# A change to a kernel

A Trainium2 kernel in raw Bass. Each change is traced through the code before it is run; then its result is given, and at the end why.

## The inputs

From the reference program:

~~~python
kernel_name = 'mk_perceiver_d1_seqx_r4_199f71'
~~~

The reference program's inputs, by name, type and shape:

~~~text
x: float32 [32, 64, 512]
ctx_2048: float32 [32, 256, 512]
mask_BxS2_bk0: bool [32, 256]
L0_attn_wq_a_w: float32 [384, 512]
L0_attn_wq_a_b: float32 [384]
L0_attn_q_norm_w: float32 [384]
L0_attn_wq_b_w: float32 [3072, 384]
L0_attn_wq_b_b: float32 [3072]
L0_attn_wkv_a_w: float32 [192, 512]
L0_attn_wkv_a_b: float32 [192]
L0_attn_kv_norm_w: float32 [128]
L0_attn_wkv_b_w: float32 [4096, 128]
L0_attn_wo_w: float32 [512, 2048]
L0_attn_wo_b: float32 [512]
L0_ffn_gate_w: float32 [512, 8]
L0_ffn_up_w: float32 [512, 2048]
L0_ffn_down_w: float32 [2048, 512]
L0_ffn_expert_weight: float32 [512, 512]
L0_ffn_ln_gamma: float32 [512]
L0_ffn_ln_beta: float32 [512]
~~~

## The kernel

This version passes the check below. Parts that the changes do not touch are left out, as marked.

~~~python
from contextlib import ExitStack
import concourse.bass as bass
from concourse import mybir
F32 = mybir.dt.float32
F32R = mybir.dt.float32r
BF16 = mybir.dt.bfloat16
U8 = mybir.dt.uint8
U16 = mybir.dt.uint16
ALU = mybir.AluOpType
ACT = mybir.ActivationFunctionType
AX_X = mybir.AxisListType.X
P = 128
BATCH, SEQ, HID, CTX = 32, 64, 512, 256
TOK = BATCH * SEQ
PAIRS = TOK // P
KH = HID // P
HEADS, QLR, KVLR, NOPE, ROPE, VD = 16, 384, 128, 128, 64, 128
KQ = QLR // P
QKD = NOPE + ROPE
ZW = QLR + KVLR + ROPE
# ... lines 21 to 30 left out
def bcast_rows(ap, rows=P):
    return ap.rearrange("(a d) -> a d", a=1).broadcast_to([rows, ap.shape[0]])
# ... lines 33 to 38 left out
def room(shape, dt=F32):
    n = BYTES[dt]
    for d in shape[1:]:
        n *= d
    return -(-n // 32) * 32
class Area:
    def __init__(self, nc, stage, at, end):
        self.nc, self.stage, self.at, self.end = nc, stage, at, end
    def __call__(self, name, shape, dt=F32):
        t = self.nc.alloc_sbuf_tensor_at(self.stage + "_" + name, shape, dt, offset=self.at)
        self.at += room(shape, dt)
        assert self.at <= self.end, (name, self.at, self.end)
        return t
    def pair(self, name, shape):
        return self(name + "_hi", shape, F32R), self(name + "_lo", shape, F32R)
WQ_COLS = HEADS * QKD
RAW_A, RAW_B = 2 * HEADS * P + KQ * WQ_COLS + 6 * HID, 10 * HID
OVER_X = 10
class Memory:
    def __init__(self, nc):
        def at(name, shape, offset, dt=F32):
            return nc.alloc_sbuf_tensor_at("m_" + name, shape, dt, offset=offset)
# ... lines 61 to 67 stand in the diff
        self.causal = kept("causal", [P, SEQ])
        self.q_bias, self.rope_bias = kept("q_bias", [P, HEADS]), kept("rope_bias", [P, HP])
        self.neg_half, self.eps = kept("neg_half", [P, 4]), kept("eps", [P, 4])
        tile = room([P, HID])
        half = room([P, HEADS * P])
        wq, wvo = room([P, KQ, WQ_COLS]), room([P, HEADS, HID])
        self.raw = at("raw", [P, RAW_A + RAW_B], base)
        self.keys_raw = self.raw[:, 0:HEADS * P].rearrange("p (h c) -> p h c", h=HEADS)
        self.values_raw = self.raw[:, HEADS * P:2 * HEADS * P].rearrange("p (h c) -> p h c", h=HEADS)
# ... lines 77 to 83 stand in the diff
        self.wvo_lo = at("wvo_lo", [P, HEADS, HID], base + 2 * half + wq, F32R)
        tail = base + 2 * half + wq + wvo
        self.x_tiles = tail - OVER_X * tile
        ctx = tail + (PAIRS - OVER_X) * tile
        self.loads = Area(nc, "m", tail, ctx)
        self.contexts = Area(nc, "x", ctx, ctx + 8 * KH * tile)
        self.rest = Area(nc, "x", ctx + 8 * KH * tile, end)
        self.wq_hi = at("wq_hi", [P, KQ, WQ_COLS], ctx, F32R)
# ... lines 92 to 97 stand in the diff
            return (over(name + "_hi", shape, hi, F32R), over(name + "_raw", shape, lo), over(name + "_lo", shape, lo, F32R))
        self.up = weight("up", [P, KH, INTER], ctx, base + 2 * half)
        self.down = weight("down", [P, KI, HID], ctx + wq, base + 2 * half + wq)
        up = room([P, KH, INTER])
        quad, part, z_in = 4 * tile, KH // 2 * room([P, 4 * P]), room([P, 4, ZW + ROPE])
        self.x2 = [over("x2_0", [P, 4, HID], tail), over("x2_1", [P, 4, HID], a)]
        self.xn = over("xn", [P, HID], tail + z_in)
        ex = room([P, KH, NEXP + HID])
        ex_at = a + quad
        self.ex = weight("ex", [P, KH, NEXP + HID], ex_at, ex_at + ex)
        self.h = over("h", [P, 2, 512], low)
        start, slots = ex_at + 2 * ex, 6 * tile
        self.hT = ([over(f"hT_hi{n}", [P, 4 * P], start + n * tile, F32R) for n in range(6)],
                   [over(f"hT_lo{n}", [P, 4 * P], base + n * tile, F32R) for n in range(6)])
        self.y = [over("y0", [P, HID], tail + quad), over("y1", [P, HID], base + slots),
                  over("y2", [P, HID], low + 2 * tile), over("y3", [P, HID], base + slots + tile)]
# ... lines 114 to 127 stand in the diff
            ctx.enter_context(nc.psum_tensor("b_" + n, [P, 512], F32))
            for n in "turn0 free score prob turn1 read z0 z1".split())
        self.ring = [self.turn0, self.free, self.score, self.prob]
def stage_x(nc, ctx, A, scratch, mem, banks, w):
    sb, pair = mem.rest, mem.rest.pair
    x_all = nc.alloc_sbuf_tensor_at("x_x_all", [P, PAIRS, HID], F32, offset=mem.x_tiles)
    RING = 4
# ... lines 135 to 138 left out
    w_raw = nc.alloc_sbuf_tensor_at("x_w_raw", [P, KH, ZW], F32, offset=sb.at)
# ... lines 140 to 156 left out
    stats = [sb("stats0", [P, 6]), sb("stats1", [P, 6])]
# ... lines 158 to 170 left out
    s = {n: ctx.enter_context(nc.semaphore("x_" + n)) for n in (
# ... lines 172 to 174 left out
        "stats0 var0 eps0 rstd0 shift0 norm0 turned0 xT0 stats1 var1 eps1 rstd1 shift1 norm1 turned1 xT1_hi xT1_lo "
        "scored maxed exped inverted validated p_turned pT "
        "read x1_done z_made z_biased squared q_var q_rstd q_scaled z_parts z_kv z_rope").split()}
# ... lines 178 to 183 left out
    ZH = ZW // 2
    def has(p):
        return 0 <= p < PAIRS
    def slots(slot):
# ... lines 188 to 194 left out
    def sync(sp):
# ... lines 196 to 255 left out
        slots(slot)
        return dict(store_z=store_z, store_x1=store_x1)
    def gpsimd(pool):
# ... lines 259 to 264 left out
        g.affine_select(out=ident[:], in_=ident[:], compare_op=ALU.not_equal, fill=1.0, base=0,
# ... lines 266 to 305 left out
        slots(slot)
        return dict(latent_rstd=latent_rstd, rstd_of=rstd_of, rotate=rotate)
    def scalar(act):
        a = nc.scalar
        flat = "p k n -> p (k n)"
        def norm(k, p, dst, src):
            act.wait_ge(s[f"shift{k}"], p + 1)
            act.wait_ge(s[f"turned{k}"], p)
            a.activation(dst[:], src, ACT.Identity, scale=rstd[k][:], bias=shift[k][:]).then_inc(s[f"norm{k}"], 1)
        def turned0(p):
            act.wait_ge(s["turned0"], p + 1)
            act.wait_ge(s["scored"], p)
            a.copy(xnT0[:].rearrange(flat), b_turn0[:]).then_inc(s["xT0"], 1)
        def turned1_hi(p, par):
# ... lines 320 to 322 left out
            a.copy(xnT1[par][0][:].rearrange(flat), b_turn1[:]).then_inc(s["xT1_hi"], 1)
# ... lines 324 to 328 left out
        def turned_probs(p):
            act.wait_ge(s["p_turned"], p + 1)
            act.wait_ge(s["read"], p)
            a.copy(pT[:].rearrange(flat), b_prob[:, 0:CTX]).then_inc(s["pT"], 1)
# ... lines 333 to 338 left out
        def scale_q(p, par):
            act.wait_ge(s["q_rstd"], p + 1)
            act.wait_ge(s[f"z_stored{par}"], 8 * (p - par))
            a.activation(zbuf[:, par, 0:QLR], zb[:, par, 0:QLR], ACT.Copy, scale=q_rstd[:, 0:1]).then_inc(s["q_scaled"], 1)
# ... lines 343 to 362 left out
        slots(slot)
        return dict(turned_probs=turned_probs, turned1_hi=turned1_hi, squares=squares, scale_q=scale_q,
                    norm1=lambda p: norm(1, p, xn1, x_all[:, p]))
    def vector(dve):
# ... lines 367 to 369 left out
        def split(lo, src, hi, done):
            v.tensor_tensor(lo, src, hi.bitcast(F32), ALU.subtract).then_inc(done, 1)
        def var(k, p, src):
            n = count(dve, held, p + 1)
            v.bn_stats(stats[k][:], src).then_inc(s[f"stats{k}"], 1)
            dve.wait_ge(s["x_loaded0"], 16)
            dve.wait_ge(s[f"shift{k}"], p)
            dve.wait_ge(s[f"stats{k}"], n)
            v.bn_aggr(mean_var[k][:], stats[k][:]).then_inc(s[f"var{k}"], 1)
# ... lines 379 to 386 left out
        def latent_var(p):
            dve.wait_ge(s["q_rstd"], p)
            dve.wait_ge(s["squared"], 2 * (p + 1))
            for n, width in enumerate((QLR, KVLR)):
                v.tensor_scalar(q_var[:, n:n + 1], ssq[:, n:n + 1], 1.0 / width, 1e-6, ALU.mult, ALU.add).then_inc(s["q_var"], 1)
# ... lines 392 to 396 left out
        def turned1_lo(p, par):
# ... lines 398 to 400 left out
            split(xnT1[par][1][:].rearrange(flat), b_turn1[:], xnT1[par][0][:].rearrange(flat), s["xT1_lo"])
# ... lines 402 to 419 left out
        def bias(p, par):
            for n in range(2):
# ... lines 422 to 427 left out
                cols = slice(ZH * n, ZH * n + ZH)
                v.tensor_tensor(zb[:, par, cols], b_z[n][:, 0:ZH], qkv_b[:, cols], ALU.add).then_inc(s["z_biased"], 1)
        def slot(p, par):
# ... lines 431 to 446 left out
            if p == 2:
                dve.wait_ge(s["w_hi"], 1)
                split(w_lo[:].rearrange(flat), w_raw[:].rearrange(flat), w_hi[:].rearrange(flat), s["w_lo"])
# ... lines 450 to 453 left out
        slots(slot)
        return dict(turned1_lo=turned1_lo, latent_var=latent_var, residual=residual,
                    latent_kv=latent_kv, bias=bias)
    def tensor(pe):
# ... lines 458 to 470 left out
        def project(p, par):
# ... lines 472 to 475 left out
            for n in range(2):
                pe.wait_ge(s["z_biased"], 2 * p)
                cols = slice(ZH * n, ZH * n + ZH)
                for k in range(KH):
                    mm = mm3(nc, b_z[n][:, 0:ZH], (xnT1_hi[:, k], xnT1_lo[:, k]), (w_hi[:, k, cols], w_lo[:, k, cols]),
                             k == 0, k == KH - 1)
                mm.then_inc(s["z_made"], 1)
        def score(p):
# ... lines 484 to 490 left out
            for k in range(KH):
                if p == 0 and k % 2 == 0:
                    pe.wait_ge(s[f"ctxT_first{k // 2}"], 16)
                for b in range(2):
                    rows = slice(SEQ * b, SEQ * b + SEQ)
                    mm = t.matmul(b_score[rows, 0:CTX], xnT0[:, k, rows], ctxT[:, p % RING, k, CTX * b:CTX * b + CTX],
                                  start=False, stop=k == KH - 1)
            mm.then_inc(s["scored"], 1)
        def read(p):
# ... lines 500 to 503 left out
            for c in range(chunks):
                for b in range(2):
                    rows = slice(SEQ * b, SEQ * b + SEQ)
                    mm = t.matmul(b_read[rows], pT[:, c, rows], ctx_in[:, p % RING, chunks * b + c],
                                  start=c == 0, stop=c == chunks - 1)
            mm.then_inc(s["read"], 1)
# ... lines 510 to 528 left out
        slots(slot)
        return dict(read=read, project=project, turn1=turn1)
# ... lines 531 to 538 left out
def stage_m(nc, ctx, A, scratch, mem, banks, w, x):
    NP_COLS = HEADS * NOPE
    T4 = 4
    TT = T4 * P
    GROUPS = PAIRS // T4
    HU = 4
    UNITS = HEADS // HU
    PE_COLS = HU * ROPE
    TILES = (2, 3, 0, 1)
    def sem_set(names):
        return {n: ctx.enter_context(nc.semaphore("m_" + n)) for n in names.split()}
    wq_hi, wq_lo, wvo_hi, wvo_lo = mem.wq_hi, mem.wq_lo, mem.wvo_hi, mem.wvo_lo
    q_bias, rope_bias, ident, causal = mem.q_bias, mem.rope_bias, mem.ident, mem.causal
    load, low, sb = mem.loads, mem.low, Area(nc, "m", *mem.after)
    z_in = load("z_in", [P, T4, ZW + ROPE])
    wo_b = load("wo_b", [P, HID])
    by_sin, swapped = low("by_sin", [P, TT]), low("swapped", [P, TT])
    cos, sin = low("cos", [P, SEQ]), low("sin", [P, SEQ])
    HB = T4 * HU
    mx, es, rs = low("mx", [P, HB]), low("es", [P, HB]), low("rs", [P, HB])
    x1 = sb("x1", [P, T4, HID])
    oT_lo = sb("oT_lo", [P, HU, TT], F32R)
    kv_hi, kv_lo = sb.pair("kv", [P, T4, KVLR])
    keys_all = sb("keys", [P, 2, T4, 2, SEQ])
# ... lines 563 to 565 left out
    sc, pT_hi, pT_lo, oT_hi = mem.sc, mem.pT_hi, mem.pT_lo, mem.oT_hi
    HALF = HB * SEQ // 2
    z_t = scratch["z"].rearrange("(g j p) d -> g p j d", j=T4, p=P)
    z_loaded = ctx.enter_context(nc.semaphore("m_z_loaded"))
    def load_z(sp, g):
        sp.dma_start(z_in[:, :, 0:ZW], z_t[g]).then_inc(z_loaded, 16)
        sp.dma_start(z_in[:, :, ZW:ZW + ROPE], z_t[g][:, :, QLR + KVLR:ZW]).then_inc(z_loaded, 16)
    b_q, b_s, b_w, b_r = ([banks.z0, banks.z1], [banks.turn0, banks.free], [banks.score, banks.prob], [banks.turn1, banks.read])
    b_o = [b_q, b_r]
# ... lines 575 to 581 stand in the diff
    def slots(eng, slot):
        for n in range(UNITS):
            slot(0, n, n)
        with eng.Fori(1, GROUPS - 1) as g:
            for n in range(UNITS):
                slot(g, n, g * UNITS + n)
        for n in range(UNITS - 1):
            slot(GROUPS - 1, n, UNITS * (GROUPS - 1) + n)
    def runs(g, n, lag=0):
        if not isinstance(g, int):
            return True
        u = UNITS * g + n - lag
        return 0 <= u < UNITS * GROUPS
    def has_next(g):
        return not isinstance(g, int) or g + 1 < GROUPS
    def sync(sp):
# ... lines 598 to 605 left out
        def store_x2(g):
            sp.wait_ge(s["x2_done"], T4 * UNITS * (g + 1))
            sp.dma_start(x2_t[g], x1[:]).then_inc(s["x2_stored"], 16)
        def swap(u):
            for m in range(HU // 2):
                sp.wait_ge(s["by_sin"], 2 * u + m + 1)
                sp.wait_ge(s["qpe_done"], 2 * u + m)
                for quad in range(4):
                    to, of = slice(32 * quad, 32 * quad + 32), slice(32 * (quad ^ 1), 32 * (quad ^ 1) + 32)
                    sp.dma_start(swapped[to], by_sin[of]).then_inc(s["swapped"], 16)
        def load_x1(g):
            sp.dma_start(x1[:], x1_t[g]).then_inc(s["x1_loaded"], 16)
        def slot(g, n, u, z_read):
            swap(u)
            if n == 0:
                sp.wait_ge(s["kv_lo"], g + 1)
                sp.wait_ge(s["k_turned1"], g + 1)
                if has_next(g):
# ... lines 624 to 626 left out
            if n == 1 and runs(g, n, UNITS):
# ... lines 628 to 630 left out
        def groups(z_read):
            load_x1(0)
            slots(sp, lambda g, n, u: slot(g, n, u, z_read))
        return dict(load_tables=load_tables, first_z=first_z, groups=groups, swap=swap, store_x2=store_x2)
    def gpsimd(pool):
# ... lines 636 to 638 left out
        for half in range(2):
            rows = slice(SEQ * half, SEQ * half + SEQ)
            q.affine_select(out=causal[rows], in_=causal[rows], compare_op=ALU.is_ge, fill=-BIG, base=0,
                            pattern=[[1, SEQ]], channel_multiplier=-1).then_inc(s["consts"], 1)
# ... lines 643 to 652 left out
        def norm(u):
            pool.wait_ge(s["inverted"], u + 1)
            e = sc[:].rearrange("p (n k) -> p n k", k=SEQ)
            q.tensor_tensor(e, e, rs[:].unsqueeze(2).broadcast_to([P, HB, SEQ]), ALU.mult).then_inc(s["normed"], 1)
        def slot(g, n, u):
            if runs(g, n, 1):
# ... lines 659 to 662 left out
        def groups():
            pool.wait_ge(s["tables"], 48)
            slots(pool, slot)
        return dict(groups=groups, rope_add=rope_add, norm=norm)
    def scalar(act):
        a = nc.scalar
        def latent(g, j):
            act.wait_ge(s["zq_turned"], T4 * g + j + 1)
            act.wait_ge(s["q_made"], 4 * UNITS * g)
            act.wait_ge(s["rope_made"], 2 * UNITS * g)
            a.copy(zT_hi[:, :, P * j:P * j + P],
                   b_r[j % 2][:, 0:KQ * P].rearrange("p (k n) -> p k n", k=KQ)).then_inc(s["zq_hi"], 1)
        def keys(g, half, bank):
            act.wait_ge(s[f"k_turned{half}"], g + 1)
            act.wait_ge(s["scored"], UNITS * g)
            a.copy(keys_all[:, :, 2 * half:2 * half + 2].rearrange("p x j b k -> p x (j b k)"),
# ... lines 679 to 685 stand in the diff
            act.wait_ge(s["scored"], u)
            a.activation(qT[:, h], b_q[h % 2][:], ACT.Identity,
                         bias=q_bias[:, HU * n + h:HU * n + h + 1]).then_inc(s["q_done"], 1)
# ... lines 689 to 700 stand in the diff
        def exp(u):
            for half in range(2):
                act.wait_ge(s["shifted"], 2 * u + half + 1)
                a.activation(sc[:, HALF * half:HALF * half + HALF], sc[:, HALF * half:HALF * half + HALF],
                             ACT.Exp, scale=SCALE).then_inc(s["exped"], 1)
        def slot(g, n, u, values_hi):
            head = isinstance(u, int)
            if runs(g, n, 1):
# ... lines 709 to 714 left out
            if n == 3 and has_next(g):
                for j in range(2):
                    latent(g + 1, j)
            if runs(g, n, 1):
# ... lines 719 to 722 left out
            if n == 3 and has_next(g):
                for j in range(2, T4):
                    latent(g + 1, j)
            if runs(g, n, 1):
# ... lines 727 to 729 left out
            if n == 3 and has_next(g):
                for half in range(2):
                    keys(g + 1, half, b_w[half])
        return dict(latent=latent, keys=keys, exp=exp,
                    groups=lambda values_hi: slots(act, lambda g, n, u: slot(g, n, u, values_hi)), q_part=q_part,
                    probs=probs, out=out)
    def vector(dve):
        v = nc.vector
        def split(lo, src, hi, done):
            v.tensor_tensor(lo, src, hi.bitcast(F32), ALU.subtract).then_inc(done, 1)
        def latent(g, j):
            dve.wait_ge(s["zq_hi"], T4 * g + j + 1)
            split(zT_lo[:, :, P * j:P * j + P], b_r[j % 2][:, 0:KQ * P].rearrange("p (k n) -> p k n", k=KQ),
                  zT_hi[:, :, P * j:P * j + P], s["zq_lo"])
        def values(g):
            dve.wait_ge(s["kv_hi"], g + 1)
            split(kv_lo[:], z_in[:, :, QLR:QLR + KVLR], kv_hi[:], s["kv_lo"])
        def rotate(n, u, m):
            def times(table, dst, done):
                v.scalar_tensor_tensor(dst.rearrange("p (b q) -> p b q", q=SEQ),
                                       b_r[m][:].rearrange("p (b q) -> p b q", q=SEQ),
                                       rope_bias[:, HU // 2 * n + m:HU // 2 * n + m + 1],
                                       table[:].unsqueeze(1).broadcast_to([P, 2 * T4, SEQ]), ALU.add, ALU.mult).then_inc(s[done], 1)
            dve.wait_ge(s["rope_made"], 2 * u + m + 1)
            dve.wait_ge(s["swapped"], 64 * (2 * u + m))
            times(sin, by_sin[:], "by_sin")
            dve.wait_ge(s["scored"], u)
            times(cos, qpe[:, m], "by_cos")
# ... lines 758 to 764 stand in the diff
                split(oT_lo[:, :, 2 * P * half:2 * P * half + 2 * P].rearrange("p h (j b q) -> p b j h q", j=2, b=2)[:, b],
                      b_o[half][b][:].rearrange("p (j h q) -> p j h q", j=2, h=HU),
                      oT_hi[:, :, 2 * P * half:2 * P * half + 2 * P].rearrange("p h (j b q) -> p b j h q", j=2, b=2)[:, b], s["oT_lo"])
        def mask(u):
            dve.wait_ge(s["scored"], u + 1)
            for h in range(2):
                v.tensor_tensor(sc[:].rearrange("p (n h q) -> p n h q", h=2, q=SEQ)[:, :, h],
                                b_s[h][:].rearrange("p (n q) -> p n q", q=SEQ),
                                causal[:].unsqueeze(1).broadcast_to([P, HB // 2, SEQ]), ALU.add).then_inc(s["masked"], 1)
        def shift(u):
            for half in range(2):
                dve.wait_ge(s["s_turned"], 2 * u + half + 1)
                rows = b_s[half][:].rearrange("p (n k) -> p n k", k=SEQ)
                top = mx[:, HB // 2 * half:HB // 2 * half + HB // 2]
                v.tensor_reduce(top, rows, AX_X, ALU.max).then_inc(s["maxed"], 1)
                dve.wait_ge(s["maxed"], 2 * u + half + 1)
                v.tensor_tensor(sc[:, HALF * half:HALF * half + HALF].rearrange("p (n k) -> p n k", k=SEQ), rows,
                                top.unsqueeze(2).broadcast_to([P, HB // 2, SEQ]), ALU.subtract).then_inc(s["shifted"], 1)
        def invert(u):
            dve.wait_ge(s["exped"], 2 * (u + 1))
            dve.wait_ge(s["normed"], u)
            v.tensor_reduce(es[:], sc[:].rearrange("p (n k) -> p n k", k=SEQ), AX_X, ALU.add).then_inc(s["added"], 1)
            dve.wait_ge(s["added"], u + 1)
            v.reciprocal(rs[:], es[:]).then_inc(s["inverted"], 1)
        def residual(g, u, i):
            dve.wait_ge(s["projected"], T4 * u + i + 1)
            dve.wait_ge(s["x1_biased"], T4 * g + i + 1)
            if not (isinstance(u, int) and u == 0):
                dve.wait_ge(s["x2_done"], T4 * u + i - (T4 - 1))
            v.tensor_tensor(x1[:, TILES[i]], b_w[i % 2][:], x1[:, TILES[i]], ALU.add).then_inc(s["x2_done"], 1)
        def slot(g, n, u, values_lo, first_var):
            head = isinstance(u, int)
            def add(i):
                if runs(g, n, 2):
                    residual(g if n >= 2 else g - 1, u - 2, i)
            if runs(g, n, 1):
# ... lines 801 to 807 left out
            if head and u >= UNITS * GROUPS - 3:
                first_var(2 * (u - UNITS * GROUPS + 3))
            if n == 3 and has_next(g):
                latent(g + 1, 0)
            add(1)
            if n == 3 and has_next(g):
                latent(g + 1, 1)
            if runs(g, n, 1):
# ... lines 816 to 818 left out
                    values_lo(HEADS - w.LATE + j)
            add(2)
            if n == 3 and has_next(g):
                latent(g + 1, 2)
                latent(g + 1, 3)
# ... lines 824 to 833 stand in the diff
            rotate((n + 1) % UNITS, u + 1, 0)
        def groups(values_lo, first_var):
            rotate(0, 0, 0)
            slots(dve, lambda g, n, u: slot(g, n, u, values_lo, first_var))
        def tables():
            dve.wait_ge(s["tables"], 48)
            dve.wait_ge(s["consts"], 2)
        return dict(latent=latent, groups=groups, rotate=rotate, invert=invert, probs=probs, out=out,
                    mask=mask, shift=shift, residual=residual, tables=tables)
    def tensor(pe):
        t_ = nc.tensor
        def turn(dst, src, n):
            for k in range(n):
                last = t_.transpose(dst[:, P * k:P * k + P], src(k), ident[:])
            return last
        def turn_latent(g, j):
            pe.wait_ge(z_loaded, 32 * (g + 1))
            if j < 2:
                pe.wait_ge(s["by_cos"], 2 * UNITS * g)
# ... lines 853 to 855 left out
        def turn_keys(g, half, bank):
            if not (isinstance(g, int) and g == 0):
                pe.wait_ge(s["x2_done"], T4 * (UNITS * g - 2))
            for k in range(2):
                last = turn(bank[:, 2 * P * k:2 * P * (k + 1)],
                            lambda j: z_in[:, 2 * half + j, P * (KQ + k):P * (KQ + k + 1)], 2)
            last.then_inc(s[f"k_turned{half}"], 1)
        def rope_half(g, n, u, m):
            if n == 0:
                pe.wait_ge(s["zq_lo"], T4 * (g + 1))
            if not (isinstance(u, int) and u < 2):
                pe.wait_ge(s["oT_lo"], 4 * (u - 2) + m + 1)
            elif u == 1:
                pe.wait_ge(s["by_cos"], m + 1)
            first = NP_COLS + PE_COLS * n + P * m
            cols = slice(first, first + P)
            for k in range(KQ):
                mm = mm3(nc, b_r[m][:], (wq_hi[:, k, cols], wq_lo[:, k, cols]), (zT_hi[:, k], zT_lo[:, k]), k == 0, k == KQ - 1)
            mm.then_inc(s["rope_made"], 1)
        def turn_scores(u):
            pe.wait_ge(s["masked"], 2 * (u + 1))
            for half in range(2):
                turn(b_s[half], lambda k: sc[:, HALF * half + P * k:HALF * half + P * k + P], HB // 4).then_inc(s["s_turned"], 1)
        def q_unit(g, n, u):
            for h in range(HU):
                if h < 2:
                    if isinstance(u, int) and u == 0:
                        pe.wait_ge(s["k_done"], h + 1)
                    if not (isinstance(u, int) and u < 2):
                        pe.wait_ge(s["oT_lo"], 4 * (u - 2) + 2 + h + 1)
# ... lines 886 to 889 left out
                cols = slice(NOPE * (HU * n + h), NOPE * (HU * n + h) + NOPE)
                for k in range(KQ):
                    mm = mm3(nc, b_q[h % 2][:], (wq_hi[:, k, cols], wq_lo[:, k, cols]), (zT_hi[:, k], zT_lo[:, k]),
                             k == 0, k == KQ - 1)
                mm.then_inc(s["q_made"], 1)
        def turn_probs(u):
            pe.wait_ge(s["normed"], u + 1)
            for half in range(2):
                turn(b_s[half], lambda k: sc[:, HALF * half + P * k:HALF * half + P * k + P], HB // 4).then_inc(s["p_turned"], 1)
        def project(n, u, i):
            pe.wait_ge(s["oT_lo"], 4 * u + (2 if i < 2 else 4))
            pe.wait_ge(s["x2_done"], T4 * u + i - 1 if not isinstance(u, int) or T4 * u + i else 0)
            tok = slice(P * TILES[i], P * TILES[i] + P)
            for h in range(HU):
                head = HU * n + h
                mm = mm3(nc, b_w[i % 2][:], (oT_hi[:, h, tok], oT_lo[:, h, tok]), (wvo_hi[:, head], wvo_lo[:, head]),
                         h == 0, h == HU - 1)
            mm.then_inc(s["projected"], 1)
        def weigh(g, u, half, last=False):
            pe.wait_ge(s["kv_lo"], g + 1)
            if not last:
                pe.wait_ge(s["q_done"], 4 * (u + 2))
                pe.wait_ge(s["by_cos"], 2 * (u + 2))
            pe.wait_ge(s["pT_lo"], 2 * u + half + 1)
# ... lines 914 to 925 stand in the diff
            pe.wait_ge(s["k_done"], 2 * (g + 1))
            pe.wait_ge(s["pT_lo"], 2 * u)
            out = [bank[:].rearrange("p (j m q) -> p j m q", j=T4, m=HU // 2) for bank in b_s]
            for j in range(T4):
                for h in range(2):
                    for b in range(2):
                        rows, tok = slice(SEQ * b, SEQ * b + SEQ), slice(SEQ * (2 * j + b), SEQ * (2 * j + b) + SEQ)
                        t_.matmul(out[h][rows, j], keys_all[:, 0, j, b], qT[:, h::2, tok], start=j == 0, stop=False)
            for j in range(T4):
                for h in range(2):
                    for b in range(2):
                        rows, of = slice(SEQ * b, SEQ * b + SEQ), slice(SEQ * h, SEQ * h + SEQ)
                        tok = slice(SEQ * (2 * j + b), SEQ * (2 * j + b) + SEQ)
                        mm = t_.matmul(out[h][rows, j], keys_all[of, 1, j, b], qpe[of, :, tok], start=False,
                                       stop=j == T4 - 1)
            mm.then_inc(s["scored"], 1)
        def slot(g, n, u, fill_values):
            def before(lag):
                return (g, n - lag) if n >= lag else (g - 1, n - lag + UNITS)
            def project_tile(i):
                if runs(g, n, 2):
# ... lines 947 to 949 left out
            if n == 0 and runs(g, n, 2):
# ... lines 951 to 957 left out
            if n == 3 and has_next(g):
                turn_latent(g + 1, 0)
            project_tile(1)
            if n == 3 and has_next(g):
                turn_latent(g + 1, 1)
            if runs(g, n, 1):
                turn_probs(u - 1)
            if head and u == 1:
                for j in range(2, w.LATE):
                    fill_values(HEADS - w.LATE + j)
            project_tile(2)
            if n == 3 and has_next(g):
# ... lines 970 to 987 stand in the diff
        return dict(turn_latent=turn_latent, turn_keys=turn_keys, rope_half=rope_half, groups=groups, q_unit=q_unit,
                    project=project, turn_probs=turn_probs, weigh=weigh, scores=scores,
                    turn_scores=turn_scores)
    return dict(sync=sync, gpsimd=gpsimd, scalar=scalar, vector=vector, tensor=tensor, s=s, b_q=b_q,
                ALL=UNITS * GROUPS)
class Weights:
# ... lines 994 to 996 left out
    ROPE_ROUNDS = 2
# ... lines 998 to 1000 left out
    def __init__(self, nc, ctx, A, mem, banks):
# ... lines 1002 to 1004 left out
        self.s = {n: ctx.enter_context(nc.semaphore("w_" + n)) for n in
                  "vec_loaded keys_loaded raw_loaded last_loaded turned cols filled hi lo biased q_bias rope".split()}
# ... lines 1007 to 1014 left out
    def rope_cols(self, n):
        width = HEADS * ROPE // self.ROPE_ROUNDS
        return slice(HEADS * NOPE + width * n, HEADS * NOPE + width * n + width)
# ... lines 1018 to 1033 left out
    def turn_vectors(self, pe):
        pe.wait_ge(self.s["vec_loaded"], 16)
        self.nc.tensor.transpose(self.banks.free[:, 0:VECTORS + HP], self.vec_rows[:],
                                 self.mem.ident[0:VECTORS + HP, 0:VECTORS + HP]).then_inc(self.s["turned"], 1)
    def fill_bias(self, pe, first, behind):
        pe.wait_ge(self.s["keys_loaded"], 16)
        pe.wait_ge(self.s["cols"], 2)
        for j in range(first, behind):
            mm = self.nc.tensor.matmul(self.banks.free[:, j:j + 1], self.mem.keys_raw[:, j], self.b_col[:, j:j + 1],
                                       start=True, stop=True)
        if behind == HEADS:
            mm.then_inc(self.s["biased"], 1)
    def columns(self, dve):
        dve.wait_ge(self.s["turned"], 1)
        self.nc.vector.tensor_copy(self.mem.rope_bias[:], self.banks.free[:, VECTORS:VECTORS + HP]).then_inc(self.s["cols"], 1)
        self.nc.vector.tensor_copy(self.vec_cols[:], self.banks.free[:, 0:VECTORS]).then_inc(self.s["cols"], 1)
    def tensor(self, pe):
        t, s, mem = self.nc.tensor, self.s, self.mem
        def fill_keys(f):
# ... lines 1053 to 1060 left out
            for j in range(self.R):
                mm = t.matmul(self.bank(f)[:, NOPE * j:NOPE * j + NOPE],
                              mem.wq_raw[:, k, NOPE * (first + j):NOPE * (first + j) + NOPE],
                              mem.keys_raw[:, first + j], start=True, stop=True)
            mm.then_inc(s["filled"], 1)
# ... lines 1066 to 1072 left out
    def scalar(self, act):
        a, s, mem = self.nc.scalar, self.s, self.mem
        def keys_hi(f):
            act.wait_ge(s["cols"], 2)
            act.wait_ge(s["filled"], f + 1)
            a.activation(mem.wq_hi[:, f % KQ, self.key_cols(f)], self.bank(f)[:], ACT.Copy,
                         scale=self.q_norm[:, f % KQ:f % KQ + 1]).then_inc(s["hi"], 1)
        def values_hi(j):
            act.wait_ge(s["filled"], self.KEY_FILLS + j + 1)
            a.copy(mem.wvo_hi[:, j], self.bank(self.KEY_FILLS + j)[:]).then_inc(s["hi"], 1)
        return dict(keys_hi=keys_hi, values_hi=values_hi)
    def vector(self, dve):
        v, s, mem = self.nc.vector, self.s, self.mem
        def keys_lo(f):
            dve.wait_ge(s["hi"], f + 1)
            k, cols = f % KQ, self.key_cols(f)
            v.scalar_tensor_tensor(mem.wq_lo[:, k, cols], self.bank(f)[:], self.q_norm[:, k:k + 1], mem.wq_hi[:, k, cols].bitcast(F32),
                                   ALU.mult, ALU.subtract).then_inc(s["lo"], 1)
        def bias():
            dve.wait_ge(s["biased"], 1)
            v.tensor_copy(mem.q_bias[:], self.banks.free[:, 0:HEADS]).then_inc(s["q_bias"], 1)
# ... lines 1094 to 1098 left out
    def gpsimd(self, pool):
        g, s, mem = self.nc.gpsimd, self.s, self.mem
        def rope_scaled(n):
            pool.wait_ge(s["raw_loaded"], 16 * self.RAW_LOADS)
            pool.wait_ge(s["cols"], 2)
# ... lines 1104 to 1114 left out
def stage_f(nc, ctx, A, scratch, out, mem, banks, m):
    T4 = 4
    TT = T4 * P
    GROUPS = PAIRS // T4
    LAST = GROUPS - 1
    HALF = HID // 2
# ... lines 1121 to 1123 left out
    def sem_set(names):
        return {n: ctx.enter_context(nc.semaphore("f_" + n)) for n in names.split()}
# ... lines 1126 to 1132 left out
    stats, mv, ve, rstd, top, scale = mem.stats, mem.mv, mem.ve, mem.rstd, mem.top, mem.scale
    b_u, b_d = [banks.turn1, banks.read], [banks.score, banks.prob, banks.z0, banks.z1]
    b_e, b_g = banks.free, banks.turn0
    b_t = [banks.free, banks.turn0]
    first_t = [banks.free, banks.free, banks.turn1, banks.read]
# ... lines 1138 to 1144 left out
    s = sem_set("x2_loaded0 x2_loaded1 small out_stored0 out_stored1 stats0 var0 eps0 rstd0 norm0 "
                "stats1 var1 eps1 rstd1 scaled1 turned xT_hi xT_lo up relu squared h_hi h_lo "
                "w_hi w_lo expert top sum2 weighted down summed x2_beta out_done")
# ... lines 1148 to 1160 left out
    AT = {name: c for c, name in enumerate(ORDER)}
# ... lines 1162 to 1168 left out
    FLIGHT = 3
    w_loaded = [ctx.enter_context(nc.semaphore(f"f_w_loaded{n}")) for n in range(FLIGHT)]
    loaded_after = [16 * sum(len(chunks[d][3]) for d in range(c % FLIGHT, c + 1, FLIGHT)) for c in range(CHUNKS)]
    def sync(sp):
        def load_x2(g):
# ... lines 1174 to 1180 stand in the diff
                sp.wait_ge(w_loaded[c % FLIGHT], loaded_after[c - FLIGHT])
            for dst, src in chunks[c][3]:
                sp.dma_start(dst, src).then_inc(w_loaded[c % FLIGHT], 16)
        def load_small():
            sp.dma_start(gamma[:], bcast_rows(A["L0_ffn_ln_gamma"])).then_inc(s["small"], 16)
# ... lines 1186 to 1202 left out
    def gpsimd(pool):
        q = nc.gpsimd
        def rsqrt(k, g):
            pool.wait_ge(s[f"var{k}"], T4 * (g + 1))
            q.tensor_tensor(ve[k][:], mv[k][:, :, 1], eps[:], ALU.add).then_inc(s[f"eps{k}"], 1)
            pool.wait_ge(s[f"eps{k}"], g + 1)
            q.tensor_tensor(rstd[k][:], ve[k][:], neg_half[:], ALU.pow).then_inc(s[f"rstd{k}"], 1)
        def rsqrt_last(j):
            pool.wait_ge(s["var1"], T4 * LAST + j + 1)
            q.tensor_tensor(ve[1][:, j:j + 1], mv[1][:, j, 1:2], eps[:, 0:1], ALU.add).then_inc(s["eps1"], 1)
            pool.wait_ge(s["eps1"], LAST + j + 1)
            q.tensor_tensor(rstd[1][:, j:j + 1], ve[1][:, j:j + 1], neg_half[:, 0:1], ALU.pow).then_inc(s["rstd1"], 1)
# ... lines 1215 to 1221 stand in the diff
            q.tensor_tensor(hT_lo[k % 6][:], h[:, k % 2], hT_hi[k % 6][:].bitcast(F32), ALU.subtract).then_inc(s["h_lo"], 1)
        def add_beta(g, j):
            pool.wait_ge(s["small"], 32)
            pool.wait_ge(s["norm0"], T4 * (g + 1))
            q.tensor_tensor(x2[g % 2][:, j], x2[g % 2][:, j], beta[:], ALU.add).then_inc(s["x2_beta"], 1)
# ... lines 1227 to 1242 left out
    def scalar(act):
        a = nc.scalar
        def round_weights(c):
            hi, raw, _, _ = chunks[c]
            if ORDER[c] == "ex":
                act.wait_ge(m["s"]["projected"], 4 * m["ALL"])
            act.wait_ge(w_loaded[c % FLIGHT], loaded_after[c])
            a.copy(hi, raw).then_inc(s["w_hi"], 1)
        def turned(g, j):
# ... lines 1252 to 1255 left out
            a.copy(xnT_hi[:, :, P * j:P * j + P], bank_t(g, j)[:].rearrange("p (k n) -> p k n", k=KH)).then_inc(s["xT_hi"], 1)
# ... lines 1257 to 1262 left out
        def h_round(g, c):
# ... lines 1264 to 1267 left out
            a.copy(hT_hi[k % 6][:], h[:, k % 2]).then_inc(s["h_hi"], 1)
        def weigh(g, j):
# ... lines 1270 to 1272 left out
            a.activation(y[j][:, 0:HALF], b_e[:, NEXP:NEXP + HALF], ACT.Copy, scale=scale[:, j:j + 1]).then_inc(s["weighted"], 1)
            a.activation(y[j][:, HALF:], b_g[:, 0:HALF], ACT.Copy, scale=scale[:, j:j + 1]).then_inc(s["weighted"], 1)
# ... lines 1275 to 1289 left out
    def vector(dve):
        v = nc.vector
        def var(k, g, j, src):
            v.bn_stats(stats[k][:, j], src).then_inc(s[f"stats{k}"], 1)
            dve.wait_ge(s[f"stats{k}"], T4 * g + j + 1)
            v.bn_aggr(mv[k][:, j], stats[k][:, j]).then_inc(s[f"var{k}"], 1)
# ... lines 1296 to 1298 left out
        def norm0(g, j):
# ... lines 1300 to 1302 left out
            v.tensor_scalar(xn[:], x2[g % 2][:, j], mv[0][:, j, 0:1], rstd[0][:, j:j + 1],
# ... lines 1304 to 1317 left out
        def gate(g, j):
            dve.wait_ge(s["expert"], T4 * g + j + 1)
            v.max(top[:, j], b_e[:, 0:NEXP]).then_inc(s["top"], 1)
            dve.wait_ge(s["top"], T4 * g + j + 1)
            if g:
                dve.wait_ge(s["weighted"], 2 * T4 * g)
            v.tensor_tensor(scale[:, j:j + 1], top[:, j, 0:1], top[:, j, 1:2], ALU.add).then_inc(s["sum2"], 1)
# ... lines 1325 to 1332 left out
        def scale_gamma(g, j):
            dve.wait_ge(s["small"], 32)
            dve.wait_ge(s["var1"], T4 * g + j + 1)
            v.scalar_tensor_tensor(y[j][:], y[j][:], mv[1][:, j, 0:1], gamma[:], ALU.subtract, ALU.mult).then_inc(s["scaled1"], 1)
# ... lines 1337 to 1374 left out
    def tensor(pe):
# ... lines 1376 to 1385 left out
        def up(g, c):
# ... lines 1387 to 1393 left out
            cols = slice(P * c, P * c + P)
            for n in range(KH):
                mm = mm3(nc, bank_u(k)[:], (up_hi[:, n, cols], up_lo[:, n, cols]),
                         (xnT_hi[:, n], xnT_lo[:, n // 2, n % 2]), n == 0, n == KH - 1)
            mm.then_inc(s["up"], 1)
        def expert(g, j):
# ... lines 1400 to 1403 left out
            cols = slice(P * j, P * j + P)
            for k in range(KH):
                mm3(nc, b_e[:, 0:NEXP + HALF], (xnT_hi[:, k, cols], xnT_lo[:, k // 2, k % 2, cols]),
                    (ex_hi[:, k, 0:NEXP + HALF], ex_lo[:, k, 0:NEXP + HALF]), k == 0, k == KH - 1)
            for k in range(KH):
                mm = mm3(nc, b_g[:, 0:HALF], (xnT_hi[:, k, cols], xnT_lo[:, k // 2, k % 2, cols]),
                         (ex_hi[:, k, NEXP + HALF:], ex_lo[:, k, NEXP + HALF:]), k == 0, k == KH - 1)
            mm.then_inc(s["expert"], 1)
        def down(g, c, j):
            slot = (KI * g + c) % 6
            cols = slice(P * j, P * j + P)
            return mm3(nc, b_d[j][:], (hT_hi[slot][:, cols], hT_lo[slot][:, cols]), (down_hi[:, c], down_lo[:, c]),
                       c == 0, c == KI - 1)
        def down_step(g, c):
            if g == 0 and c % PART == 0:
                pe.wait_ge(s["w_lo"], AT[f"down{c // PART}"] + 1)
            if g == 0 and c == 0:
                pe.wait_ge(m["s"]["x2_done"], 4 * m["ALL"])
            pe.wait_ge(s["h_lo"], KI * g + c + 1)
            for j in range(T4):
                if g and c == 0:
                    pe.wait_ge(s["summed"], T4 * (g - 1) + j + 1)
                mm = down(g, c, j)
            mm.then_inc(s["down"], 1)
# ... lines 1428 to 1433 left out
        def tail(g):
            if g == 0:
                pe.wait_ge(s["w_lo"], AT["down3"] + 1)
            for j in range(T4):
                if g < LAST:
                    turn(g + 1, j)
                for c in range(KI - LAG, KI):
                    if j == 0:
                        pe.wait_ge(s["h_lo"], KI * g + c + 1)
                    mm = down(g, c, j)
                mm.then_inc(s["down"], 1)
# ... lines 1445 to 1451 left out
def program(nc, A, scratch, out):
    with ExitStack() as ctx:
# ... lines 1454 to 1584 left out
        def _(dve):
# ... lines 1586 to 1644 left out
            m["mask"](U)
# ... lines 1646 to 1672 left out
        def _(pe):
# ... lines 1674 to 1693 left out
            for half in range(2):
                m["turn_keys"](0, half, M["b_q"][half])
# ... lines 1696 to 1701 left out
            m["rope_half"](0, 0, 0, 0)
            m["rope_half"](0, 0, 0, 1)
# ... lines 1704 to 1723 left out
            m["scores"](G, U)
            m["project"](2, U - 1, 0)
            m["turn_scores"](U)
# ... lines 1727 to 1743 left out
def rope_tables():
    import numpy as np
    inv = (1.0 / np.float32(10000.0) ** (np.arange(0, ROPE, 2, dtype=np.float32) / np.float32(ROPE))).astype(np.float32)
    f = np.arange(SEQ, dtype=np.float32)[:, None] * inv[None, :]
# ... lines 1748 to 1753 left out
def picks():
    import numpy as np
    one = 0x3F80
    rows = np.zeros((BATCH, TOK), np.uint16)
    rows[np.arange(TOK) // SEQ, np.arange(TOK)] = one
    return rows
def laid_out(inputs):
# ... lines 1761 to 1766 left out
    rows = np.concatenate([inputs["L0_attn_wq_a_b"], inputs["L0_attn_wkv_a_b"], inputs["L0_attn_kv_norm_w"]])
    return {
        "small": np.concatenate([np.concatenate([np.concatenate(rope_tables(), 1)] * 2, 0), np.tile(rows, (P, 1))], 1),
# ... lines 1770 to 1780 left out
def kernel(**inputs):
# ... lines 1782 to 1791 left out
    out = nc.dram_tensor("out_dram", (BATCH, SEQ, HID), F32, kind="ExternalOutput").ap()
# ... lines 1793 to 1797 left out
~~~

## The check

Each version is built for the chip and then run in the instruction-level simulator with its race detector on. The run must end, and the outputs must be finite and agree with the reference within bounds. A version can fail by a data race, a semaphore race, a deadlock, NaN or inf, wrong values, a read of memory that it has not written, or a refusal by the build. The simulator fills memory that was never written with NaN and refuses most reads of bytes that still belong to an earlier tile.

## Change 1, to the kernel above

~~~diff
--- before.py
+++ after.py
@@ -61,7 +61,7 @@
         low = -(-nc.sbuf_base // 64) * 64
         base, top = low + 7168, 229344
         self.low = Area(nc, "m", low, base)
-        end = top - 2176
+        end = top - 1568
         kept = Area(nc, "m", end, top)
         self.vec_rows, self.vec_cols = kept("vec_rows", [VECTORS + HP, P]), kept("vec_cols", [P, VECTORS])
         self.ident = kept("ident", [P, P])
@@ -77,7 +77,7 @@
         self.wq_raw = self.raw[:, 2 * HEADS * P:2 * HEADS * P + KQ * WQ_COLS].rearrange("p (k n) -> p k n", k=KQ)
         self.out_raw = self.raw[:, 2 * HEADS * P + KQ * WQ_COLS:].rearrange("p (h n) -> p h n", h=HEADS)
         unit = [P, HEADS // 4 * 2 * P]
-        self.sc, self.pT_hi = at("sc", unit, base), at("pT_hi", unit, base, F32R)
+        self.sc = at("sc", unit, base)
         self.pT_lo = at("pT_lo", unit, base + room(unit), F32R)
         self.oT_hi = at("oT_hi", [P, HEADS // 4, 4 * P], base + 2 * room(unit), F32R)
         self.wq_lo = at("wq_lo", [P, KQ, WQ_COLS], base + 2 * half, F32R)
@@ -92,6 +92,8 @@
         self.wvo_hi = at("wvo_hi", [P, HEADS, HID], ctx + wq, F32R)
         a = ctx + wq + wvo
         self.after = (a, end)
+        at_low = low + 2 * room([P, 4 * P]) + 2 * room([P, SEQ]) + 3 * room([P, HEADS])
+        self.pT_hi = [at("pT_hi0", [P, 512], at_low, F32R), at("pT_hi1", [P, 512], end - 64 - tile, F32R)]
         def over(name, shape, offset, dt=F32):
             return nc.alloc_sbuf_tensor_at("f_" + name, shape, dt, offset=offset)
         def weight(name, shape, hi, lo):
@@ -114,14 +116,15 @@
         self.gamma = over("gamma", [P, HID], start + slots)
         self.beta = over("beta", [P, HID], start + slots + tile)
         xnT_hi = over("xnT_hi", [P, KH, 4 * P], start + slots + 2 * tile, F32R)
-        assert start + slots + 2 * tile + quad <= end
+        assert start + slots + 2 * tile + quad <= end - 64 - tile
         at_lo = base + 2 * half + up
         xnT_lo = over("xnT_lo", [P, 2, (ctx + up - at_lo) // 4], at_lo, F32R)
         self.xnT = (xnT_hi, xnT_lo[:, :, 0:part // 4].rearrange("p a (k n) -> p a k n", k=KH // 2))
-        free = Area(nc, "f", low + 3 * tile, base)
-        self.stats, self.mv = ([free(f"{name}{n}", [P, 4, width]) for n in range(2)] for name, width in (("stats", 6), ("mv", 2)))
+        free, behind = Area(nc, "f", at_low + tile, base), Area(nc, "f", low + 3 * tile, at_low + tile)
+        self.stats = [free("stats0", [P, 4, 6]), behind("stats1", [P, 4, 6])]
+        self.mv = [free(f"mv{n}", [P, 4, 2]) for n in range(2)]
         self.ve, self.rstd = ([free(f"{name}{n}", [P, 4]) for n in range(2)] for name in ("ve", "rstd"))
-        self.top, self.scale = free("top", [P, 4, 8]), free("scale", [P, 4])
+        self.top, self.scale = behind("top", [P, 4, 8]), free("scale", [P, 4])
 class Banks:
     def __init__(self, nc, ctx):
         (self.turn0, self.free, self.score, self.prob, self.turn1, self.read, self.z0, self.z1) = (
@@ -575,7 +578,7 @@
     s = sem_set("x1_loaded x1_biased tables x2_stored setup consts "
                 "zq_turned zq_hi zq_lo k_turned0 k_turned1 k_done kv_hi kv_lo rope_made by_sin swapped by_cos "
                 "qpe_done q_made q_done scored masked s_turned maxed shifted exped added inverted normed p_turned pT_hi pT_lo "
-                "pv oT_hi oT_lo projected x2_done")
+                "pv0 pv1 oT_hi oT_lo projected x2_done")
     x1_t = scratch["x1"].rearrange("(g j p) d -> g p j d", j=T4, p=P)
     x2_t = scratch["x2"].rearrange("(g j p) d -> g p j d", j=T4, p=P)
     SCALE = float(QKD) ** -0.5
@@ -679,7 +682,8 @@
                    bank[:].rearrange("p (x n) -> p x n", x=2)).then_inc(s["k_done"], 1)
         def values(g):
             act.wait_ge(z_loaded, 32 * (g + 1))
-            act.wait_ge(s["pv"], UNITS * g)
+            act.wait_ge(s["pv0"], UNITS * g)
+            act.wait_ge(s["pv1"], UNITS * g)
             a.copy(kv_hi[:], z_in[:, :, QLR:QLR + KVLR]).then_inc(s["kv_hi"], 1)
         def q_part(n, u, h):
             act.wait_ge(s["q_made"], 4 * u + h + 1)
@@ -689,12 +693,13 @@
         def probs(u):
             for half in range(2):
                 act.wait_ge(s["p_turned"], 2 * u + half + 1)
-                act.wait_ge(s["pv"], u)
-                a.copy(pT_hi[:, HALF * half:HALF * half + HALF], b_s[half][:]).then_inc(s["pT_hi"], 1)
+                act.wait_ge(s["pv0"], u)
+                act.wait_ge(s["pv1"], u)
+                a.copy(pT_hi[half][:], b_s[half][:]).then_inc(s["pT_hi"], 1)
         def out(u):
-            act.wait_ge(s["pv"], u + 1)
             act.wait_ge(s["projected"], T4 * u)
             for half in (1, 0):
+                act.wait_ge(s[f"pv{half}"], u + 1)
                 for b in range(2):
                     a.copy(oT_hi[:, :, 2 * P * half:2 * P * half + 2 * P].rearrange("p h (j b q) -> p b j h q", j=2, b=2)[:, b],
                            b_o[half][b][:].rearrange("p (j h q) -> p j h q", j=2, h=HU)).then_inc(s["oT_hi"], 1)
@@ -758,7 +763,7 @@
         def probs(u):
             for half in range(2):
                 dve.wait_ge(s["pT_hi"], 2 * u + half + 1)
-                split(pT_lo[:, HALF * half:HALF * half + HALF], b_s[half][:], pT_hi[:, HALF * half:HALF * half + HALF], s["pT_lo"])
+                split(pT_lo[:, HALF * half:HALF * half + HALF], b_s[half][:], pT_hi[half][:], s["pT_lo"])
         def out(u, half):
             for b in range(2):
                 dve.wait_ge(s["oT_hi"], 4 * u + 2 * (1 - half) + b + 1)
@@ -824,10 +829,9 @@
             add(3)
             if head and u >= UNITS * GROUPS - 3:
                 first_var(2 * (u - UNITS * GROUPS + 3) + 1)
+            mask(u)
             if runs(g, n, 1):
                 out(u - 1, 1)
-            mask(u)
-            if runs(g, n, 1):
                 out(u - 1, 0)
             if n == 0:
                 values(g)
@@ -914,12 +918,12 @@
             for j in (2 * half, 2 * half + 1):
                 cols = slice(HU * SEQ * (j % 2), HU * SEQ * (j % 2 + 1))
                 of = slice(HU * SEQ * j, HU * SEQ * (j + 1))
-                for n, (kv, p) in enumerate(((kv_hi, pT_lo), (kv_lo, pT_hi), (kv_hi, pT_hi))):
+                p_lo, p_hi = pT_lo[:, of], pT_hi[half][:, cols]
+                for n, (kv, p) in enumerate(((kv_hi, p_lo), (kv_lo, p_hi), (kv_hi, p_hi))):
                     for b in range(2):
                         rows = slice(SEQ * b, SEQ * b + SEQ)
-                        mm = t_.matmul(b_o[j // 2][b][:, cols], kv[rows, j], p[rows, of], start=n == 0, stop=n == 2)
-            if half:
-                mm.then_inc(s["pv"], 1)
+                        mm = t_.matmul(b_o[j // 2][b][:, cols], kv[rows, j], p[rows], start=n == 0, stop=n == 2)
+            mm.then_inc(s[f"pv{half}"], 1)
         def scores(g, u):
             pe.wait_ge(s["q_done"], 4 * (u + 1))
             pe.wait_ge(s["qpe_done"], 2 * (u + 1))
@@ -970,18 +974,21 @@
                 turn_latent(g + 1, 2)
                 turn_latent(g + 1, 3)
             project_tile(3)
+            scores(g, u)
+            ahead = (g, n + 1) if n < 3 else (g + 1, 0)
             if runs(g, n, 1):
                 if n == 3 and has_next(g):
                     pe.wait_ge(s["zq_lo"], T4 * (g + 2))
-                for half in range(2):
+                for half in (1, 0):
                     weigh(before(1)[0], u - 1, half)
-            scores(g, u)
-            if n == 3 and has_next(g):
-                for half in range(2):
-                    turn_keys(g + 1, half, b_w[half])
-            ahead = (g, n + 1) if n < 3 else (g + 1, 0)
-            rope_half(*ahead, u + 1, 0)
-            turn_scores(u)
+                if n == 3 and has_next(g):
+                    for half in range(2):
+                        turn_keys(g + 1, half, b_w[half])
+                turn_scores(u)
+                rope_half(*ahead, u + 1, 0)
+            else:
+                rope_half(*ahead, u + 1, 0)
+                turn_scores(u)
             rope_half(*ahead, u + 1, 1)
         def groups(fill_values):
             slots(pe, lambda g, n, u: slot(g, n, u, fill_values))
@@ -1174,7 +1181,8 @@
             sp.dma_start(x2[g % 2][:], x2_t[g]).then_inc(s[f"x2_loaded{g % 2}"], 16)
         def load_weights(c):
             if ORDER[c] == "ex":
-                sp.wait_ge(m["s"]["pv"], m["ALL"])
+                sp.wait_ge(m["s"]["pv0"], m["ALL"])
+                sp.wait_ge(m["s"]["pv1"], m["ALL"])
             if ORDER[c].startswith("down"):
                 sp.wait_ge(m["s"]["projected"], 4 * (m["ALL"] - DOWN_CHUNKS + int(ORDER[c][4:]) + 1))
             if c >= FLIGHT:
@@ -1215,7 +1223,8 @@
         def low_part(g, c):
             k = KI * g + c
             if k == 0:
-                pool.wait_ge(m["s"]["pv"], m["ALL"])
+                pool.wait_ge(m["s"]["pv0"], m["ALL"])
+                pool.wait_ge(m["s"]["pv1"], m["ALL"])
             if k == 4:
                 pool.wait_ge(m["s"]["projected"], 4 * m["ALL"])
             pool.wait_ge(s["h_hi"], k + 1)
~~~

### Trace

1. Hunks in order.
- `Memory`: `end` moves from `top - 2176` to `top - 1568`. `pT_hi` leaves the bytes of `sc` and becomes two [P,512] tiles at `at_low` and `end - 64 - tile`.
- Stage f areas: the `xnT_hi` assert tightens. `stats1` and `top` go to `behind`; `stats0`, `mv`, `ve`, `rstd`, `scale` go to `free`.
- `sem_set`: `pv` splits into `pv0`, `pv1`.
- scalar `values`, `probs`, `out`: waits follow the split; `out` waits per half.
- vector `probs` takes the new tiles; `mask(u)` moves ahead of `out(u-1, 1)`.
- tensor `weigh`: operands re-sliced, an increment per half.
- tensor `slot`: `scores(g, u)` goes ahead of `weigh(u-1)`, halves run (1, 0), `turn_scores` goes ahead of `rope_half(.., 0)`, with an else arm for u=0.
- stage f `load_weights` and `low_part` wait on both semaphores.

2. Does the kept area still hold? `vec_rows` 512, `ident` 512, `causal` 256, `q_bias` 64, `rope_bias` 32 (`HU // 2 * n + m` reaches 7, taking HP as 8), `neg_half` 32 and `eps` 32 sum to 1440 bytes. That leaves 128 for `vec_cols`, so VECTORS may be up to 32. Its definition is left out. The printed users are `q_norm` (3 columns) and `b_col` (16), 19 columns, 96 bytes, total 1536. The fit holds on what is visible; 33 or more vectors would trip the assert.

3. Low area. `by_sin` and `swapped` take 4096, `cos` and `sin` 512, `mx`, `es`, `rs` 192, in all 4800. `at_low` is low + 2·2048 + 2·256 + 3·64 = low + 4800. `pT_hi0` spans 4800..6848, directly behind `rs`. `free` then has 6848..7168, which is 320 bytes: `stats0` 96, `mv` 64, `ve` 64, `rstd` 64, `scale` 32, total 320. This fits exactly, and the assert is `<=`.

4. `behind` starts at low + 6144, with `stats1` 96 and `top` 128, inside `pT_hi0`. `y2` at low + 4096..6144 overlaps it too. Can stage f write any of them while the last `weigh` still reads? `top` is written after `expert`. `expert` needs the ex weights, whose load waits `pv0` and `pv1` for `m["ALL"]`. `y2` comes from the same bank results. `stats1` belongs to the norm of the down result; `down_step` waits `x2_done` for all units. The early `first_var` uses index 0 tiles, which lie above 6848. No overlap in time.

5. `pT_hi1`. Here end = 227776, so the tile is 225664..227712. a = low + 7168 + 16384 + 69632 + 12288 + 69632 = low + 175104. Stage m from a: `x1` 8192, `oT_lo` 8192, kv pair 4096, `keys` 4096; lines 563 to 565 are left out, and by use they hold `qT` 8192, `qpe` 4096 and the `zT` pair 12288. That is 49152. The f side needs a + 8192 + 2·ex + 12288 + 4096 + 8192, at least a + 49408 with eight experts, and is asserted to stay below `end - 64 - tile`. Hence the m tiles end below `pT_hi1` whenever that assert holds, which needs low near 1.1 KiB or less. `nc.sbuf_base` is not printed, so the assert itself cannot be evaluated.

6. Could stage x buffers in `mem.rest` still be read when `pT_hi1` is first written? ACT writes it in `probs(0)` after `p_turned`, which follows PE `turn_probs`, Pool `normed`, and DVE `inverted`. All three engines are past their stage x work by then. Stage x stores by DMA are the only readers not ordered by that chain; their waits are in left-out lines.

7. PE order at u=5 (g=1, n=1). `scores(1, 5)` waits `q_done` 24, `qpe_done` 12, `k_done` 4, `pT_lo` 10. `pT_lo` 10 means both halves of unit 4 have been read out of `b_s`, so overwriting turn0 and free is safe. Then `weigh(4)` waits `q_done` 4·(4+2)=24 and `by_cos` 12: `b_q` and `b_r` have been read. Half 1 goes to `b_r`, half 0 to `b_q`, in separate banks.

8. The old aliasing made `mask` wait for `weigh`. Now `mask(5)` writes `sc` while `weigh(4)` reads `pT_hi`, elsewhere. `sc`'s last reader is `turn_probs(4)`, issued before `scores(5)`; the Trainium skill's TensorE page says matmuls complete in program order, so `scored` 6 covers it. `pT_lo` at base + 4096 does not touch `sc`.

9. Rewriting `pT_hi`: ACT `probs(5)` waits `pv0` and `pv1` at 5, i.e. units 0..4 weighed, and DVE rewrites `pT_lo` only after `pT_hi`. Indices: j=3 gives half 1, `cols` 256:512 in `pT_hi[1]`, `of` 768:1024 in `pT_lo`. Partition rows agree with `kv[rows, j]`. Legal and consistent.

10. Is there a cycle? PE `turn_scores(5)` waits `masked` 12 from DVE `mask(5)`, which needs only `scored` 6. DVE then waits `oT_hi` for half 1, from ACT, after `pv1` 5 and `projected` 16; `project_tile(3)` of unit 3 precedes `scores`. PE `rope_half(.., 6, 0)` waits `oT_lo` 4·4+1=17, DVE's first split of `out(4, 1)`, on `b_r[0]`; m=1 waits 18. `oT_hi` counts in half order 1, 0, matching `2 * (1 - half) + b + 1`. Every wait points backward.

11. First trip u=0: `runs(0,0,1)` is false, so the else arm keeps rope, `turn_scores`, rope; `rope_half(u=1)` waits `by_cos`. Group edge u=7 (n=3): `zq_lo` 4·(g+2) is waited before `weigh` rewrites `b_r`, and `turn_keys` waits `x2_done` 24, all of unit 5, given by DVE before `mask(7)`. ACT `keys` waits `scored` 8, which `scores(7)` gives. At u=8, `values(2)` waits both at 8, given by `weigh(7)` in that slot.

12. Tail: the last unit's calls are in left-out lines; either half order gives both increments. Stage f `low_part` needs `sc` and `pT_lo` free, and both semaphores at ALL follow the final `turn_probs` on PE.

13. The orders close. Riskiest is `mask(u)` running over `sc` during `weigh(u-1)`, closed by the separate `pT_hi` tiles and `scored`. What remains is space (VECTORS, `sbuf_base`) and stage x leftovers under `pT_hi1`, neither shown to fail. The forecast is a pass, with a build refusal as the next likeliest result.

Verdict before the run: it passes the check (chance of passing: 77 in 100).

### Result

The version passed the check.

## Why change 1 passed

A near version read memory that it had not written, or went out of bounds:

~~~text
RuntimeError: Attempt to read data for sbuf tensor m_pT_hi_59 (id: 16) accessed memory that's potentially conflicting with
  - m_sc_58 (line 60, 
~~~

From that version to this one (the hunks that bear on the fault; 2 others are left out):

~~~diff
--- before.py
+++ after.py
@@ -78,5 +78,5 @@
         self.out_raw = self.raw[:, 2 * HEADS * P + KQ * WQ_COLS:].rearrange("p (h n) -> p h n", h=HEADS)
         unit = [P, HEADS // 4 * 2 * P]
-        self.sc, self.pT_hi = at("sc", unit, base), at("pT_hi", unit, base, F32R)
+        self.sc = at("sc", unit, base)
         self.pT_lo = at("pT_lo", unit, base + room(unit), F32R)
         self.oT_hi = at("oT_hi", [P, HEADS // 4, 4 * P], base + 2 * room(unit), F32R)
@@ -93,4 +93,6 @@
         a = ctx + wq + wvo
         self.after = (a, end)
+        at_low = low + 2 * room([P, 4 * P]) + 2 * room([P, SEQ]) + 3 * room([P, HEADS])
+        self.pT_hi = [at("pT_hi0", [P, 512], at_low, F32R), at("pT_hi1", [P, 512], end - 64 - tile, F32R)]
         def over(name, shape, offset, dt=F32):
             return nc.alloc_sbuf_tensor_at("f_" + name, shape, dt, offset=offset)
@@ -693,5 +696,5 @@
                 act.wait_ge(s["pv0"], u)
                 act.wait_ge(s["pv1"], u)
-                a.copy(pT_hi[:, HALF * half:HALF * half + HALF], b_s[half][:]).then_inc(s["pT_hi"], 1)
+                a.copy(pT_hi[half][:], b_s[half][:]).then_inc(s["pT_hi"], 1)
         def out(u):
             act.wait_ge(s["projected"], T4 * u)
@@ -761,5 +764,5 @@
             for half in range(2):
                 dve.wait_ge(s["pT_hi"], 2 * u + half + 1)
-                split(pT_lo[:, HALF * half:HALF * half + HALF], b_s[half][:], pT_hi[:, HALF * half:HALF * half + HALF], s["pT_lo"])
+                split(pT_lo[:, HALF * half:HALF * half + HALF], b_s[half][:], pT_hi[half][:], s["pT_lo"])
         def out(u, half):
             for b in range(2):
@@ -916,8 +919,9 @@
                 cols = slice(HU * SEQ * (j % 2), HU * SEQ * (j % 2 + 1))
                 of = slice(HU * SEQ * j, HU * SEQ * (j + 1))
-                for n, (kv, p) in enumerate(((kv_hi, pT_lo), (kv_lo, pT_hi), (kv_hi, pT_hi))):
+                p_lo, p_hi = pT_lo[:, of], pT_hi[half][:, cols]
+                for n, (kv, p) in enumerate(((kv_hi, p_lo), (kv_lo, p_hi), (kv_hi, p_hi))):
                     for b in range(2):
                         rows = slice(SEQ * b, SEQ * b + SEQ)
-                        mm = t_.matmul(b_o[j // 2][b][:, cols], kv[rows, j], p[rows, of], start=n == 0, stop=n == 2)
+                        mm = t_.matmul(b_o[j // 2][b][:, cols], kv[rows, j], p[rows], start=n == 0, stop=n == 2)
             mm.then_inc(s[f"pv{half}"], 1)
         def scores(g, u):
~~~

The change puts `scores(g, u)` ahead of `weigh(before(1)[0], u - 1, half)` on PE, and `mask(u)` ahead of `out(u - 1, 1)` on DVE. `mask(u)` itself waits only `dve.wait_ge(s["scored"], u + 1)`, so it may write all of `sc` while `weigh` of unit u-1 still reads `pT_hi`. In the kernel before the change both names sit at `base`, and two orders protected them there. On PE `weigh` stood before `scores` and so came before the `scored` increment. On DVE `out(u - 1, 1)`, whose `oT_hi` wait ACT meets only after `pv`, stood before `mask(u)`.

What keeps it right now is `self.pT_hi = [at("pT_hi0", ...), at("pT_hi1", ...)]`, away from `sc`. The near version kept `at("sc", unit, base), at("pT_hi", unit, base, F32R)`, and its run stopped on a read of `m_pT_hi_59` conflicting with `m_sc_58`. The message names that pair; that `mask` was the writer and `weigh` the reader is likely, from the code.

The deciding rule comes from the code: the bytes of a tile may not be rewritten under another name before its last reader, and `scored` no longer proves that reader done. The last reader of `sc`, `turn_probs(u-1)`, is issued before `scores(u)`; the TensorE page says matmuls complete in program order, so `scored` covers it. ACT rewrites the new tiles only after `pv0` and `pv1` reach u. A chip run is not run.

The trace in hindsight. The forecast was right. Step 8 decided it, with step 9 for the rewriting of `pT_hi`.

Step 8 is false in "The old aliasing made `mask` wait for `weigh`": aliasing adds no wait. `mask` waited `scored`, and PE issued `weigh` before `scores`; DVE also ran `out(u-1, 1)`, which follows `pv` through `oT_hi`, before `mask`.

The other figures recount: 4800, the 320 bytes of `free`, `pT_hi1` at 225664..227712, 49152 against 49408, and the waits 24, 12, 10 and 17.

Steps 2 and 5 left VECTORS and `sbuf_base` open; the pass settles that both asserts hold. Steps 6, 10, 11 and 12 leaned on left-out slot, tail or DMA lines; the pass shows no fault there in the simulator.

To carry over. When a producer is moved ahead of a reader on one queue, list every write that its semaphore releases on other engines, and check whether those bytes alias a buffer the delayed reader still uses.
